# A change to a kernel

A Trainium2 kernel in raw Bass. Each change is traced through the code before it is run; then its result is given, and at the end why.

## The kernel

This version passes the check below. Parts that the changes do not touch are left out, as marked.

~~~python
import numpy as np
import concourse.bass as bass
from concourse import mybir
from contextlib import ExitStack
F32 = mybir.dt.float32
BF16 = mybir.dt.bfloat16
F16 = mybir.dt.float16
U32 = mybir.dt.uint32
U8 = mybir.dt.uint8
ACT = mybir.ActivationFunctionType
ALU = mybir.AluOpType
AX = mybir.AxisListType
P = 128
BATCH, T, D = 2, 2048, 256
N = BATCH * T
BLK = 512
NBLK = N // BLK
BPB = T // BLK
# ... lines 19 to 28 left out
NEG = -1e30
ST_T = T // P
NH = BATCH * HEADS
VW = 32
OC = VD + 1
DI = 512
CT = DI // P
NS = 16
# ... lines 37 to 51 left out
class Chain:
    def __init__(self, eng, sem, per_turn=0):
        self.eng, self.sem, self.per, self.n, self.base = eng, sem, per_turn, 0, 0
    def turn(self, base):
        self.base, self.n = base, 0
# ... lines 57 to 59 left out
    def wait(self):
        self.eng.wait_ge(self.sem, self.base + self.n + CREDIT)
    def after(self, ins):
        self.mark(ins)
        self.wait()
    def end(self):
        assert self.n == self.per, (self.n, self.per)
def phase_norm_qkv(nc, io, keep, dram):
    with ExitStack() as ctx:
        sb = lambda name, shape, dt=F32: ctx.enter_context(nc.sbuf_tensor(name, shape, dt))
        ps = lambda name, shape, dt=F32: ctx.enter_context(nc.psum_tensor(name, shape, dt))
# ... lines 71 to 73 left out
        BANKS = 3
        ITEMS = [("q", 0), ("q", 1), ("g", 0), ("u", 0), ("g", 1), ("u", 1),
                 ("q", 2), ("q", 3), ("g", 2), ("u", 2), ("g", 3), ("u", 3)]
        PER = len(ITEMS)
        assert PER % BANKS == 0
# ... lines 79 to 88 left out
        before = sb("before", [P, P])
# ... lines 90 to 100 left out
        parts = sb("parts", [P, 2, 3, BLK], BF16)
# ... lines 102 to 113 left out
        count = sb("count", [P, E])
# ... lines 115 to 130 left out
        psR = [ps(f"psRa{s}", [P, BLK]) for s in range(BANKS)]
# ... lines 132 to 154 left out
        ring_free = [sem(f"a_ring_free{s}") for s in range(BANKS)]
# ... lines 156 to 168 left out
        def item(b, kind, x):
            at = PER * b + ITEMS.index((kind, x))
            return at, at % BANKS
        @block.sync
        def _(sp):
# ... lines 174 to 186 left out
            def store(n, f):
# ... lines 188 to 191 left out
                for x in range(3):
                    sp.dma_start(rows[b, maps, x, :, q * BLK:(q + 1) * BLK], parts[:, f % 2, x])\
# ... lines 194 to 218 left out
        def _(pool):
            c = Chain(pool, pchain)
            c.after(pool.memset(keep["ident"][:], 0.0))
            c.after(pool.affine_select(out=keep["ident"][:], in_=keep["ident"][:], compare_op=ALU.not_equal, fill=1.0,
                                       base=0, pattern=[[-1, P]], channel_multiplier=1))
            c.mark(pool.iota(iota_u[:, 0:E], pattern=[[1, E]], base=0, channel_multiplier=0))
            c.mark(pool.iota(iota_u[:, E:E + NT], pattern=[[P, NT]], base=0, channel_multiplier=0))
            c.mark(pool.iota(iota_u[:, E + NT:], pattern=[[1, RT]], base=0, channel_multiplier=0))
# ... lines 227 to 231 left out
            pool.affine_select(out=before[:], in_=before[:], compare_op=ALU.is_gt, fill=0.0, base=0,
                               pattern=[[1, P]], channel_multiplier=-1).then_inc(consts, 1)
# ... lines 234 to 241 left out
        def _(dve):
            c = Chain(dve, dchain)
            def statistics(n):
# ... lines 245 to 252 left out
                dve.tensor_scalar(rstd[:], mv[:, :, 1], EPS, None, ALU.add).then_inc(stats_ready, 1)
# ... lines 254 to 263 left out
            def choose(n):
                dve.wait_ge(l_done, n + 1 + CREDIT)
                dve.wait_ge(sig_ready, n + 1 + CREDIT)
                c.after(dve.tensor_tensor(sel[:], psL, beta[:].unsqueeze(1).to_broadcast([P, TPB, E]), ALU.add))
# ... lines 268 to 283 left out
                c.after(dve.tensor_tensor(both[:], hot[:, 0], hot[:, 1], ALU.add))
                for j in range(TPB):
                    ins = dve.tensor_tensor(seen[:, j + 1], seen[:, j], both[:, j], ALU.add)
# ... lines 287 to 289 left out
            def cut(n, f):
                s = f % 2
                at, bank = item(n, "q", f)
                dve.wait_ge(ring_free[bank], at // BANKS + 1 + CREDIT)
                dve.wait_ge(parts_out[s], 96 * n + f // 2 * 48 + CREDIT)
                c.after(dve.tensor_copy(parts[:, s, 0], qf[:, s]))
                c.after(dve.tensor_tensor(rest[:], qf[:, s], parts[:, s, 0], ALU.subtract))
                c.after(dve.tensor_copy(parts[:, s, 1], rest[:]))
                c.after(dve.tensor_tensor(rest[:], rest[:], parts[:, s, 1], ALU.subtract))
                dve.tensor_copy(parts[:, s, 2], rest[:]).then_inc(parts_ready[s], 1)
                dve.wait_ge(parts_ready[s], 2 * n + f // 2 + 1 + CREDIT)
            def place_rows(n):
                dve.wait_ge(ranked, n + 1 + CREDIT)
                c.after(dve.tensor_tensor(place[:], psK, region[:].unsqueeze(1).to_broadcast([P, TPB, E]), ALU.add))
# ... lines 304 to 309 left out
                c.after(dve.tensor_reduce(picked[:].rearrange("p w k j -> p (w k j)"),
                                          pick[:].rearrange("p w k j e -> p (w k j) e"), AX.X, ALU.add))
# ... lines 312 to 317 left out
            def hidden(n, m):
                gate_at, gate_bank = item(n, "g", m)
                dve.wait_ge(ring_free[gate_bank], gate_at // BANKS + 1 + CREDIT)
# ... lines 321 to 324 left out
                dve.tensor_tensor(hT[:, m], sg[:, m % 2], psR[bank][:], ALU.mult)\
                   .then_inc(ring_free[bank], 1)
            def tables():
                dve.wait_ge(ranked, NBLK + 1 + CREDIT)
                c.after(dve.tensor_copy(count[:], psK[:, 0]))
                c.mark(dve.tensor_tensor(tail_f[:], count[:], region[:], ALU.add))
                c.mark(dve.tensor_tensor(wide[:, :, 0:NT], count[:].unsqueeze(2).to_broadcast([P, E, NT]),
# ... lines 332 to 334 left out
                c.after(dve.tensor_reduce(tiles[:], wide[:, :, 0:NT], AX.X, ALU.add))
# ... lines 336 to 339 left out
                c.after(dve.tensor_reduce(ends[:], wide2[:, :, 0:E], AX.X, ALU.add))
                c.after(dve.tensor_tensor(starts[:], ends[:], tiles[:], ALU.subtract))
                c.after(dve.scalar_tensor_tensor(out=shift[:], in0=starts[:], scalar=-float(P), in1=region[:],
                                                 op0=ALU.mult, op1=ALU.add))
                routed = iota_t[:, 0:RT].unsqueeze(1).to_broadcast([P, E, RT])
                c.mark(dve.tensor_tensor(wide, routed, starts[:].unsqueeze(2).to_broadcast([P, E, RT]), ALU.is_ge))
# ... lines 346 to 349 left out
                c.after(dve.tensor_reduce(table_f[:, 0], wide2.rearrange("p e t -> p t e"), AX.X, ALU.add))
                c.after(dve.scalar_tensor_tensor(out=wide2, in0=routed, scalar=float(P),
                                                 in1=shift[:].unsqueeze(2).to_broadcast([P, E, RT]),
                                                 op0=ALU.mult, op1=ALU.add))
                c.after(dve.tensor_tensor(wide2, wide, wide2, ALU.mult))
                c.mark(dve.tensor_reduce(table_f[:, 1], wide2.rearrange("p e t -> p t e"), AX.X, ALU.add))
# ... lines 356 to 360 left out
                c.after(dve.tensor_reduce(yshift[:], pickall, AX.X, ALU.add))
                c.after(dve.tensor_tensor(yslot_f[:], keep["slot"][:].rearrange("p b k -> p (b k)"), yshift[:],
                                          ALU.subtract))
                c.after(dve.tensor_scalar(keep["yslot"][:].rearrange("p b k -> p (b k)"), yslot_f[:], float(N), None,
                                          ALU.add))
# ... lines 366 to 388 left out
        def _(act):
# ... lines 390 to 413 left out
            def copy_rows(n, f):
# ... lines 415 to 418 left out
                act.activation(qf[:, s], psR[bank][:], ACT.Copy, scale=(1.0 / HD if f < 2 else 1.0))\
                   .then_inc(ring_free[bank], 1)
            def gate(n, m):
                at, bank = item(n, "g", m)
                act.wait_ge(ring_full, at + 1 + CREDIT)
                if MT * n + m >= 2:
                    before_at, before_bank = item(n - (m < 2), "u", (m + 2) % MT)
                    act.wait_ge(ring_free[before_bank], before_at // BANKS + 1 + CREDIT)
                act.activation(sg[:, m % 2], psR[bank][:], ACT.Silu).then_inc(ring_free[bank], 1)
# ... lines 428 to 457 left out
        def _(pe):
# ... lines 459 to 482 left out
            def product(n, kind, x):
                at, bank = item(n, kind, x)
                if at >= BANKS:
                    pe.wait_ge(ring_free[bank], at // BANKS + CREDIT)
# ... lines 487 to 490 left out
                for k in range(KD):
# ... lines 492 to 495 left out
                    ins = pe.matmul(psR[bank][:], w, xnT[n % 2][:, k], start=(k == 0), stop=(k == KD - 1))
# ... lines 497 to 511 left out
            def down(n):
                at, bank = item(n, "u", MT - 1)
                pe.wait_ge(ring_free[bank], at // BANKS + 1 + CREDIT)
# ... lines 515 to 551 left out
def max_items():
    diag = [tuple((i, i // TPB, P * (n + 1)) for i in range(n, ST_T, TPB)) for n in range(TPB)]
    masked = [diag[0], diag[1][:2], diag[1][2:]] + [(one,) for group in diag[2:] for one in group]
    full = [((i, ch, BLK),) for i in range(ST_T) for ch in range(i // TPB)]
    order = sorted([((n + 0.5) / len(part), part is full, n) for part in (masked, full) for n in range(len(part))])
    return [(a, (full if plain else masked)[n], not plain) for at, plain, n in order for a in range(2)]
def phase_experts(nc, io, keep, dram):
    with ExitStack() as ctx:
        sb = lambda name, shape, dt=F32: ctx.enter_context(nc.sbuf_tensor(name, shape, dt))
        ps = lambda name, shape, dt=F32: ctx.enter_context(nc.psum_tensor(name, shape, dt))
# ... lines 562 to 564 left out
        HALF = P // 2
        BIG = 1024
# ... lines 567 to 585 left out
        pmax = keep["pmax"]
        ITEMS = max_items()
        NEXT = TPB * BPB + 1
# ... lines 589 to 617 left out
        def known(i, lo, hi=RT):
# ... lines 619 to 627 left out
            def load(i, s):
                row = sp.value_load(at(keep["table"][0:1, 1], i), min_val=0, max_val=E * REG - P)
                if known(i, 2):
                    sp.wait_ge(x_turned, i - 1 + CREDIT)
                sp.dma_start(x[:, s], dram["rows"][bass.ds(row, P), :]).then_inc(x_in[s], 16)
            def store(i, s):
                sp.wait_ge(y_ready, i + 1 + CREDIT)
                rows = slice(N + i * P, N + (i + 1) * P) if isinstance(i, int) else bass.ds(i * P + N, P)
                sp.dma_start(dram["y"][rows, :], y[:, s]).then_inc(y_out[s], 16)
            def step(i, s):
                if known(i + 1, 0):
                    load(i + 1, 1 - s)
                if known(i - 4, 0):
                    store(i - 4, s)
            load(0, 0)
            for w, name in enumerate(("lq1", "lk1", "lq2", "lk2")):
                sp.dma_start(lam_in[:, w, :], io[name].partition_broadcast(P)).then_inc(lam_load, 16)
            steps(sp, step, 0, RT + 3)
            for s in range(2):
                sp.wait_ge(y_out[s], 16 * (RT // 2) + CREDIT)
        @block.gpsimd
        def _(pool):
            c = Chain(pool, early_made)
            c.wait()
            for n in range(RING):
                for a in range(2):
                    c.mark(pool.memset(kslabs[n][HALF * a + 32:HALF * a + HALF, :], 1.0))
            c.wait()
            q_rows = dram["q"].rearrange("b n x d t -> (b n) x d t")
            k_rows = dram["k"].rearrange("b n x d t -> (b n) x d t")
            for n in range(SLABS):
                for a in range(2):
                    row, lo = 2 * n + a, HALF * a
                    for at_, count, part in ((0, 3, 0), (3, 2, 1), (5, 1, 2)):
                        pool.dma_start(qslabs[n][lo + at_ * HD:lo + (at_ + count) * HD, :],
                                       q_rows[row, part].unsqueeze(0).to_broadcast([count, HD, T])).then_inc(early_in, 16)
                    for at_, count in ((0, 3), (3, 2), (5, 1)):
                        pool.dma_start(kslabs[n][lo + at_ * HD:lo + (at_ + count) * HD, :],
                                       k_rows[row, 0:count].rearrange("x d t -> (x d) t")).then_inc(early_in, 16)
            for a in range(2):
                c.after(pool.memset(qz[a][:], 0.0))
            for a in range(2):
                row, lo = a, HALF * a
                for at_, count, part in ((0, 3, 0), (3, 2, 1), (5, 1, 2)):
                    pool.dma_start(qz[a][lo + at_ * HD:lo + (at_ + count) * HD, :],
                                   q_rows[row, part].unsqueeze(0).to_broadcast([count, HD, T])).then_inc(early_in, 16)
            c.after(pool.memset(ident_m[:], 0.0))
            c.after(pool.memset(mask_m[:], 0.0))
            c.after(pool.affine_select(out=ident_m[:], in_=ident_m[:], compare_op=ALU.not_equal, fill=1.0, base=0,
                                       pattern=[[-1, P]], channel_multiplier=1))
            c.after(pool.affine_select(out=mask_m[:], in_=mask_m[:], compare_op=ALU.is_ge, fill=NEG, base=0,
                                       pattern=[[-1, P]], channel_multiplier=1))
# ... lines 680 to 685 stand in the diff
                for part in range(2):
                    c.after(pool.affine_select(out=ident_b[rows, part], in_=ident_b[rows, part], compare_op=ALU.not_equal,
                                               fill=1.0, base=HALF * part, pattern=[[-1, P]], channel_multiplier=1))
                    c.mark(pool.affine_select(out=mask_q[rows, part], in_=mask_q[rows, part], compare_op=ALU.is_ge,
                                              fill=NEG, base=0, pattern=[[-1, HALF]], channel_multiplier=1))
                c.wait()
                c.after(pool.affine_select(out=ident_b[rows, 1], in_=ident_b[rows, 1], compare_op=ALU.is_ge,
                                           fill=1.0, base=BIG * last - HALF, pattern=[[1, P]], channel_multiplier=-BIG))
                c.after(pool.affine_select(out=ident_b[rows, 1], in_=ident_b[rows, 1], compare_op=ALU.not_equal,
                                           fill=0.0, base=BIG * last + P - 1, pattern=[[-1, P]], channel_multiplier=-BIG))
                c.after(pool.affine_select(out=mask_q[rows, 1], in_=mask_q[rows, 1], compare_op=ALU.is_ge,
                                           fill=NEG, base=last - 1, pattern=[[0, HALF]], channel_multiplier=-1))
            c.wait()
            for odd in range(2):
                c.after(pool.affine_select(out=fold[:], in_=fold[:], compare_op=ALU.not_equal, fill=1.0,
                                           base=-VW * odd, pattern=[[-2 * VW, 2], [-1, OC]], channel_multiplier=1))
        @block.scalar
        def _(act):
            def step(i, s):
                if known(i, 0):
                    act.wait_ge(gu_done, i + 1 + CREDIT)
                    if known(i, 2):
                        act.wait_ge(h_ready, i - 1 + CREDIT)
                    act.activation(sg[:, s], psG[:, s], ACT.Silu).then_inc(sg_ready, 1)
                if known(i - 1, 0):
                    act.wait_ge(h_turned, i + CREDIT)
                    if known(i - 1, 2):
                        act.wait_ge(d_done, i - 2 + CREDIT)
                    act.copy(hT[:, 1 - s].rearrange("p m t -> p (m t)"), psH[:].rearrange("p m t -> p (m t)"))\
                       .then_inc(hT_ready, 1)
            steps(act, step, 0, RT)
        @block.vector
        def _(dve):
            def take_max(i, slot):
                for x in items_at(i, slot):
                    a, parts, masked = ITEMS[x]
                    i_, ch, w = parts[0]
                    count, lo = len(parts), BPB * i_ + ch
                    if x == 0:
                        dve.wait_ge(max_free, 1 + CREDIT)
                    dve.wait_ge(max_full, x + 1 + CREDIT)
                    dve.tensor_reduce(pmax[:, a].rearrange("p i c -> p (i c)")[:, lo:lo + (count - 1) * NEXT + 1:NEXT],
                                      psM[:, 0:count * w].rearrange("p (n w) -> p n w", w=w), AX.X, ALU.max)\
                       .then_inc(max_free, 1)
            lc = Chain(dve, lam_step)
            dve.wait_ge(lam_load, 64 + CREDIT)
            lv = lam_in[:].rearrange("p (m w) d -> p m w d", w=2)
            lc.after(dve.tensor_tensor(lam_w[:], lv[:, :, 0], lv[:, :, 1], ALU.mult))
            lc.after(dve.tensor_reduce(lam_s[:], lam_w[:], AX.X, ALU.add))
            dve.memset(pmax[:], NEG).then_inc(max_free, 1)
            def step(i, s):
                take_max(i, 0)
# ... lines 738 to 756 left out
        def _(pe):
            pe.wait_ge(keep["moe_w"], 16 * 3 * E)
            def max_product(i, slot):
                for x in items_at(i, slot):
                    a, parts, masked = ITEMS[x]
# ... lines 762 to 765 left out
                    for m, (i_, ch, w) in enumerate(parts):
                        ins = pe.matmul(psM[:, m * w:(m + 1) * w], qz[a][:, i_ * P:(i_ + 1) * P],
                                        kslabs[0][:, ch * BLK:ch * BLK + w], start=(m == 0), stop=not masked,
                                        skip_group_check=True)
                    if masked:
                        w = parts[0][2]
                        dst = psM[:, 0:len(parts) * w].rearrange("p (m w) -> p m w", w=w)
                        ins = pe.matmul(dst[:, :, w - P:w], ident_m[:], mask_m[:].unsqueeze(1).to_broadcast([P, len(parts), P]),
# ... lines 774 to 826 left out
        (keep["k2"][:], io["k2"].rearrange("(k p) f -> p k f", p=P)),
        (keep["wp"][:], io["w_proj"].rearrange("(k p) n -> p k n", p=P)),
    ]
    half = P // 2
    for i in range(2):
        for p in range(CT // 2):
            rows = slice(DI + p * 2 * P + i * P, DI + p * 2 * P + (i + 1) * P)
            got.append((keep["raw_in"][half * i:half * i + half, CT + 2 * p:CT + 2 * p + 2],
                        io["in_proj"][rows].rearrange("(j q) d -> q j d", q=half)))
    for c in range(CT):
        for i in range(2):
            at = (c - c % 2 + i) * P + c % 2 * half
            got.append((keep["raw_out"][:, :, c * P + i * half:c * P + (i + 1) * half],
                        io["out_proj"][:, at:at + half].rearrange("(k r) q -> r k q", r=P)))
    for n, name in enumerate(("conv_b", "dt_b", "D_skip")):
        for c in range(CT):
            got.append((keep["vec"][:, n, c:c + 1], io[name][c * P:(c + 1) * P].unsqueeze(1)))
    for n, name in enumerate(("s0", "s1", "s2")):
        got.append((keep["scal"][:, n:n + 1], io[name].partition_broadcast(P)))
    for g in range(P // VD):
        got.append((keep["gamma"][g * VD:(g + 1) * VD, :], io["gamma"].unsqueeze(1)))
    return got
def phase_attention(nc, io, keep, dram):
    with ExitStack() as ctx:
        sb = lambda name, shape, dt=F32: ctx.enter_context(nc.sbuf_tensor(name, shape, dt))
        ps = lambda name, shape, dt=F32: ctx.enter_context(nc.psum_tensor(name, shape, dt))
        sems = []
        sem = lambda name: credited(ctx, nc, sems, name)
        STEPS, ITEMS = score_steps(), max_items()
        NSTEP, NITEM = len(STEPS), len(ITEMS)
        TOTAL = NH * NSTEP
        BUFS = 8
        RING = 4
        BANKS = 3
        LAG = 4
        FOLD = LAG + 3
        POST = FOLD + 3
        TURN = 2
        AHEAD = 0.26
        END = TOTAL + POST + 1
        LAST = [max(k for k, s in enumerate(STEPS) if s[0] == c) for c in range(BPB)]
        DIAG = [k for k, (c, st, off, first) in enumerate(STEPS) if st >= TPB * c]
        MIX = 3
        GATHER, MIX_AT = TPB * 3 + 1, TPB * 6 + 1
        HALF = P // 2
        KM = 6 * HD
        KS = KM + 3
        NEXT = TPB * BPB + 1
        SLABS = 2
        ident_b, mask_q, fold, lam_s = (keep[x] for x in ("ident_b", "mask_q", "fold", "lam_s"))
        pmax = keep["pmax"]
        kslab = keep["kslabs"]
# ... lines 879 to 884 stand in the diff
        mpart = sb("mpart", [2 * ST_T, 3, P], BF16)
        ov = [sb(f"ov{s}", [P, BLK]) for s in range(2)]
        o = sb("o_head", [P, 2, ST_T, 2, OC])
        rs = sb("rs", [P, ST_T, 2])
        rl = sb("rl", [P, ST_T])
        o1 = sb("o1", [P, ST_T, VD])
        o2 = sb("o2", [P, ST_T, VD])
        mix_x = [sb(f"mix_x{s}", [P, D]) for s in range(MIX)]
        mix_f = [sb(f"mix_f{s}", [P, D]) for s in range(MIX)]
        routed = [sb(f"routed{s}", [P, 2, D]) for s in range(2)]
        mix_w = sb("mix_w", [P, 2, D])
        mix_s = sb("mix_s", [P, D])
        lam_e = sb("lam_e", [P, 2])
        lam = sb("lam", [P, 2])
        psS = [ps(f"psS{s}", [P, 2, BLK]) for s in range(2)]
        psR = [ps(f"psR{s}", [P, BLK]) for s in range(BANKS)]
        psV = ps("psVo", [P, BLK])
        lam_step = sem("b_lam_step")
        setup = sem("b_setup")
        slab_in = [sem(f"b_slab_in{u}") for u in range(RING)]
        mrow_in = sem("b_mrow_in")
        scores_done = sem("b_scores_done")
        prob_ready = sem("b_prob_ready")
        prob_masked = sem("b_prob_masked")
        pv_done = sem("b_pv_done")
        ov_ready = sem("b_ov_ready")
        ring_full = sem("b_ring_full")
        ring_free = [sem(f"b_ring_free{s}") for s in range(BANKS)]
        nmax_ready = sem("b_nmax_ready")
        mchain = sem("b_mchain")
        mpart_ready = sem("b_mpart_ready")
        rs_chain = sem("b_rs_chain")
        rs_ready = sem("b_rs_ready")
        pchain = sem("b_pchain")
        v_ready = sem("b_v_ready")
        post_done = sem("b_post_done")
        mix_in = [sem(f"b_mix_in{s}") for s in range(MIX)]
        gathered = [ctx.enter_context(nc.semaphore(f"b_gathered{s}")) for s in range(2)]
        mix_step = sem("b_mix_step")
        mix_out = sem("b_mix_out")
        started = sem("b_started")
        block = ctx.enter_context(nc.Block())
        q_rows = dram["q"].rearrange("b n x d t -> (b n) x d t")
        k_rows = dram["k"].rearrange("b n x d t -> (b n) x d t")
        v_rows = keep["v"][:].rearrange("p b h s d -> p (b h) s d")
        o_rows = keep["o"]
        def place_items():
            spans = [2 * (BLK - off) + 110 for c, st, off, first in STEPS]
            costs = [sum(w for i, ch, w in parts) + 100 for a, parts, masked in ITEMS]
            late, early, done = [[] for _ in STEPS], [[] for _ in STEPS], 0
            for x, cost in enumerate(costs):
                at = (done + cost / 2) / sum(costs) - AHEAD
# ... lines 937 to 962 left out
        PLACE = {fill: at for at, fill in enumerate(START + [x for fills in FILLS for x in fills])}
        def freed(eng, fill):
            at = PLACE[fill]
            eng.wait_ge(ring_free[at % BANKS], at // BANKS + 1 + CREDIT)
# ... lines 967 to 973 left out
        def _(sp):
            for s in sems:
                sp.sem_inc(s, CREDIT)
            def load(n):
# ... lines 978 to 980 left out
                for a in range(2):
# ... lines 982 to 987 left out
                    for at, count in ((0, 3), (3, 2), (5, 1)):
                        sp.dma_start(kslab[u][lo + at * HD:lo + (at + count) * HD, :],
                                     k_rows[row, 0:count].rearrange("x d t -> (x d) t")).then_inc(slab_in[u], 16)
# ... lines 991 to 1026 left out
        def _(pool):
# ... lines 1028 to 1045 left out
            def mask(n, k):
# ... lines 1047 to 1050 left out
                pool.affine_select(out=region, in_=region, compare_op=ALU.is_ge, fill=0.0, base=BLK * c + off - P * st,
                                   pattern=[[0, 2], [1, w]], channel_multiplier=-1).then_inc(prob_masked, 1)
# ... lines 1053 to 1069 left out
            def mix(n, step):
                x, f, g = mix_x[n % MIX], mix_f[n % MIX], routed[n % 2]
                if step == 0:
                    pool.wait_ge(mix_in[n % MIX], 32 * (n // MIX + 1) + CREDIT)
                    pool.wait_ge(mix_step, 4 * n + CREDIT)
                    pool.tensor_tensor(mix_s[:], x[:], f[:], ALU.add).then_inc(mix_step, 1)
# ... lines 1076 to 1079 left out
                elif step == 2:
                    pool.wait_ge(mix_step, 4 * n + 2 + CREDIT)
                    pool.tensor_tensor(mix_s[:], mix_s[:], mix_w[:, 0], ALU.add).then_inc(mix_step, 1)
                else:
                    pool.wait_ge(mix_step, 4 * n + 3 + CREDIT)
                    pool.tensor_tensor(x[:], mix_s[:], mix_w[:, 1], ALU.add).then_inc(mix_step, 1)
# ... lines 1086 to 1101 left out
                    if c == BPB - 1:
                        combine(m)
        @block.scalar
        def _(act):
            act.wait_ge(started, CREDIT)
            act.activation(lam_e[:], lam_s[:], ACT.Exp).then_inc(lam_step, 1)
            def exponentials(g):
                off = STEPS[g % NSTEP][2]
                act.wait_ge(scores_done, g + 1 + CREDIT)
                if g >= BUFS:
                    act.wait_ge(pv_done, g - BUFS + 1 + CREDIT)
                act.activation(prob[g % BUFS][:, :, off:BLK], psS[g % 2][:, :, off:BLK], ACT.Exp).then_inc(prob_ready, 1)
            def copy_sum(n, c):
                act.wait_ge(pv_done, NSTEP * n + LAST[c] + 1 + CREDIT)
                act.copy(ov[c % 2][:], psV[:]).then_inc(ov_ready, 1)
            def copy_fold(n, c):
                at = PLACE[("fold", n, c)]
                act.wait_ge(ring_full, at + 1 + CREDIT)
                if n >= 2:
                    act.wait_ge(post_done, n - 1 + CREDIT)
                act.copy(o[:, n % 2, TPB * c:TPB * c + TPB].rearrange("p i a d -> p (i a d)"),
                         psR[at % BANKS][:, 0:TPB * 2 * OC]).then_inc(ring_free[at % BANKS], 1)
            def copy_max(n):
                at = PLACE[("turn", n, 0)]
                act.wait_ge(ring_full, at + 1 + CREDIT)
                act.wait_ge(mpart_ready, n + CREDIT)
                act.copy(mT[:], psR[at % BANKS][0:2 * ST_T, 0:P]).then_inc(ring_free[at % BANKS], 1)
            copy_max(0)
            for g in range(END):
                if g < TOTAL:
                    exponentials(g)
                for kind, n, c in FILLS[g]:
                    if kind == "fold":
                        copy_fold(n, c)
                    if kind == "turn":
                        copy_max(n)
                for n, c in sums_at(g, LAG):
                    copy_sum(n, c)
        @block.vector
        def _(dve):
            lc = Chain(dve, lam_step)
            dve.wait_ge(lam_step, 1 + CREDIT)
            lc.n += 1
            lc.after(dve.tensor_tensor(lam[:, 0:1], lam_e[:, 0:1], lam_e[:, 1:2], ALU.subtract))
            lc.after(dve.tensor_scalar(lam[:, 1:2], lam[:, 0:1], LAMBDA_INIT, None, ALU.add))
            for u in range(2):
                lc.mark(dve.memset(vaug[u][:, :, VD + 1:VW], 0.0))
                ins = dve.memset(vaug[u][:, :, VD:VD + 1], 1.0)
                if u == 0:
                    lc.mark(ins)
            ins.then_inc(setup, 1)
            def take_max(n, x):
# ... lines 1154 to 1164 stand in the diff
                if n:
                    for x in range(NITEM - BANKS, NITEM):
                        freed(dve, ("max", n, x))
                if n:
                    dve.wait_ge(mpart_ready, n + CREDIT)
                dve.tensor_reduce(nmax[:], pmax[:].rearrange("p a i c -> p (a i) c"), AX.X, ALU.max, negate=True)\
                   .then_inc(nmax_ready, 1)
            def weights(n):
                freed(dve, ("fold", n, BPB - 1))
                dve.wait_ge(post_done, n + CREDIT)
                dve.reciprocal(rs[:], o[:, n % 2, :, :, VD]).then_inc(rs_chain, 1)
                dve.wait_ge(rs_chain, n + 1 + CREDIT)
                dve.tensor_scalar(rl[:], rs[:, :, 1], lam[:, 1:2], None, ALU.mult).then_inc(rs_ready, 1)
            def fills(got):
                for kind, n, x in got:
                    if kind == "max":
                        take_max(n, x)
                        if x == NITEM - 1:
                            whole_max(n)
            whole_max(0)
            fills(START)
            for g in range(END):
                fills(FILLS[g])
                for n, c in sums_at(g, POST):
                    if c == BPB - 1:
                        weights(n)
        @block.tensor
        def _(pe):
            pe.wait_ge(started, CREDIT)
            def take(fill):
                at = PLACE[fill]
                if at >= BANKS:
                    pe.wait_ge(ring_free[at % BANKS], at // BANKS + CREDIT)
                return psR[at % BANKS]
            def max_products(n, x):
                a, parts, masked = ITEMS[x]
                u, rows = n % RING, slice(HALF * a, HALF * a + KM)
                dst = take(("max", n, x))
                if x == 0:
                    if n < SLABS:
                        pe.wait_ge(keep["early_in"], 384 + 96)
                    else:
                        pe.wait_ge(slab_in[u], 192 * (n // RING + (u >= SLABS)) + CREDIT)
                for m, (i, ch, w) in enumerate(parts):
# ... lines 1209 to 1219 stand in the diff
                rows = slice(HALF * a, HALF * a + HALF)
                for part in range(2):
                    lo = w - P + HALF * part
                    ins = pe.matmul(dst[:, :, lo:lo + HALF], ident_b[rows, part],
                                    mask_q[rows, part].unsqueeze(1).to_broadcast([HALF, len(parts), HALF]),
                                    start=False, stop=True, skip_group_check=True)
                ins.then_inc(ring_full, 1)
            def turn_max(n):
                pe.wait_ge(nmax_ready, n + 1 + CREDIT)
                dst = take(("turn", n, 0))
                pe.transpose(dst[0:2 * ST_T, 0:P], nmax[:], keep["ident"][:]).then_inc(ring_full, 1)
            def fold_sum(n, c):
                pe.wait_ge(ov_ready, BPB * n + c + 1 + CREDIT)
                dst = take(("fold", n, c))
                for i in range(TPB):
                    ins = pe.matmul(dst[:, i * 2 * OC:(i + 1) * 2 * OC], ov[c % 2][:, i * P:(i + 1) * P],
                                    fold[:].rearrange("p a d -> p (a d)"), start=True, stop=True)
                ins.then_inc(ring_full, 1)
            def fills(got):
                for kind, n, x in got:
                    if kind == "max":
                        max_products(n, x)
                        max_mask(n, x)
                    elif kind == "fold":
                        fold_sum(n, x)
                    else:
                        turn_max(n)
            def scores(g, order):
                n, k = g // NSTEP, g % NSTEP
                u = n % RING
                c, st, off, first = STEPS[k]
                if k == 0:
                    pe.wait_ge(mrow_in, 96 * (n + 1) + CREDIT)
                if g >= 2:
                    pe.wait_ge(prob_ready, g - 1 + CREDIT)
                for a in order:
                    rows = slice(HALF * a, HALF * a + KS)
                    ins = pe.matmul(psS[g % 2][:, a, off:BLK], kslab[u][rows, st * P:(st + 1) * P],
                                    qslab[u][rows, c * BLK + off:(c + 1) * BLK], start=True, stop=True)
                ins.then_inc(scores_done, 1)
            def value_products(g):
                n, k = g // NSTEP, g % NSTEP
                c, st, off, first = STEPS[k]
                pe.wait_ge(prob_ready, g + 1 + CREDIT)
                if k in DIAG:
                    pe.wait_ge(prob_masked, len(DIAG) * n + DIAG.index(k) + 1 + CREDIT)
                if st == 0:
                    pe.wait_ge(v_ready, n + 1 + CREDIT)
                    pe.wait_ge(ov_ready, BPB * n + c + CREDIT)
                for a in range(2):
                    lo = (2 * a + st % 2) * VW
                    ins = pe.matmul(psV[lo:lo + VW, off:BLK], vaug[n % 2][:, st, :], prob[g % BUFS][:, a, off:BLK],
# ... lines 1272 to 1288 left out
def phase_project(nc, io, keep, dram):
    with ExitStack() as ctx:
        sb = lambda name, shape, dt=F32: ctx.enter_context(nc.sbuf_tensor(name, shape, dt))
        ps = lambda name, shape, dt=F32: ctx.enter_context(nc.psum_tensor(name, shape, dt))
# ... lines 1293 to 1366 left out
        TURNED = turned()
# ... lines 1368 to 1400 left out
        def _(act):
# ... lines 1402 to 1423 left out
            def copy_weight(x):
                act.wait_ge(wt_full, x + 1 + CREDIT)
                parts, dst, cols = TURNED[x]
                src = psN[0:dst.shape[0], x % 2, 0:len(parts) * cols]
# ... lines 1428 to 1458 left out
        def _(dve):
            def head_squares(n):
                dve.wait_ge(sq_ready, n + 1 + CREDIT)
                dve.tensor_reduce(ss[:], sq[:], AX.X, ALU.add).then_inc(ss_ready, 1)
                dve.wait_ge(ss_ready, n + 1 + CREDIT)
                dve.tensor_scalar(var[:], ss[:], 1.0 / VD, EPS, ALU.mult, ALU.add).then_inc(var_ready, 1)
# ... lines 1465 to 1476 left out
            def residual(n):
# ... lines 1478 to 1482 left out
                dve.tensor_tensor(x1[n % 2][:], psO[n % 2][:], xf[n % XF][:], ALU.add).then_inc(x1_ready, 1)
# ... lines 1484 to 1494 left out
                dve.tensor_scalar(vare[:], mv[:, :, 1], EPS, None, ALU.add).then_inc(vare_ready, 1)
# ... lines 1496 to 1508 left out
            c.after(dve.tensor_scalar(sgn[:], scal[:], 0.0, None, ALU.is_ge))
            c.after(dve.tensor_scalar(sgn[:], sgn[:], 2.0, -1.0, ALU.mult, ALU.add))
# ... lines 1511 to 1520 left out
            c.mark(dve.tensor_scalar(keep["w2"][:], keep["k2"][:], 2.0, -1.0, ALU.mult, ALU.add))
# ... lines 1522 to 1531 left out
        def _(pe):
            def turn_weight(x):
                parts, dst, cols = TURNED[x]
                if x >= 2:
                    pe.wait_ge(wt_free, x - 1 + CREDIT)
                for m, raw in enumerate(parts):
# ... lines 1538 to 1578 left out
def phase_state_space(nc, io, keep, dram, out):
    with ExitStack() as ctx:
        sb = lambda name, shape, dt=F32: ctx.enter_context(nc.sbuf_tensor(name, shape, dt))
        ps = lambda name, shape, dt=F32: ctx.enter_context(nc.psum_tensor(name, shape, dt))
# ... lines 1583 to 1594 left out
        HALF = P // 2
# ... lines 1596 to 1661 left out
        def pieces(blk):
            plan = [[] for _ in range(UNITS)]
            def put(kind, e, at, cuts):
                done = 0
                for n, count in enumerate(cuts):
                    plan[at + n].append((kind, e, done, done + count))
                    done += count
# ... lines 1669 to 1696 left out
        def places():
            got, count, until = {}, [0, 0], [0, 0]
            def take(item, at, end):
                s = 0 if until[0] <= until[1] else 1
                count[s] += 1
                got[item], until[s] = (s, count[s]), max(end, at, until[s]) + 1
# ... lines 1703 to 1779 left out
        def _(pool):
# ... lines 1781 to 1783 left out
            for part in range(3):
                rows = slice(part * 2 * NS, (part + 1) * 2 * NS)
                ins = pool.affine_select(out=pick[rows], in_=pick[rows], compare_op=ALU.is_equal, fill=0.0, base=0,
                                         pattern=[[-1, 2 * NS]], channel_multiplier=1)
                c.after(ins) if part < 2 else c.mark(ins)
            def step_size(nb, c):
                pool.wait_ge(ln_ready, 2 * nb + c // PAIR + 1 + CREDIT)
                pool.tensor_tensor(dt_[:, c], dt_[:, c], cv[:, c % PAIR], ALU.add).then_inc(dt_ready, 1)
# ... lines 1792 to 2000 left out
        def _(dve):
# ... lines 2002 to 2017 left out
            def scan(g):
# ... lines 2019 to 2025 left out
                dve.tensor_tensor_scan(h[:, g % HR], a[:, g % AR], psU[g % 2][:],
                                       0.0 if blk % BPB == 0 else state[:, c, s:s + 1],
                                       ALU.mult, ALU.add).then_inc(h_ready, 1)
# ... lines 2029 to 2034 left out
            def sign_out(nb, f):
# ... lines 2036 to 2039 left out
                dve.scalar_tensor_tensor(out=r[:, 2 * f:2 * f + 2].rearrange("p j d -> p (j d)"),
                                         in0=psW[s][:], scalar=fac[:, 1:2],
                                         in1=x1[:, 2 * f:2 * f + 2].rearrange("p j d -> p (j d)"),
                                         op0=ALU.mult, op1=ALU.add).then_inc(free[s], 1)
            def add_out(nb, j):
# ... lines 2045 to 2047 left out
                dve.tensor_tensor(r[:, 2 * j:2 * j + 2].rearrange("p j d -> p (j d)"), psW[s][:],
                                  r[:, 2 * j:2 * j + 2].rearrange("p j d -> p (j d)"), ALU.add).then_inc(free[s], 1)
# ... lines 2050 to 2052 left out
            for c in BY_HAND:
# ... lines 2054 to 2057 left out
                c_hand.after(dve.tensor_scalar(dst, xc[:, c, 0:BLK], conv_w[:, c, 0:1], vec[:, 0, c:c + 1],
                                               ALU.mult, ALU.add))
                for tap in range(1, NTAP):
                    c_hand.after(dve.scalar_tensor_tensor(out=dst, in0=xc[:, c, tap:tap + BLK],
                                                          scalar=conv_w[:, c, tap:tap + 1], in1=dst,
                                                          op0=ALU.mult, op1=ALU.add))
# ... lines 2064 to 2197 left out
                    else:
                        sign_products(blk, kind, e, lo, hi)
                if g % PAIR == 0 and g > LAG:
                    add_states((g - LAG) // PAIR)
            for k in range(SPREADS - 2, SPREADS):
                add_states(k)
            for j in range(2):
                out_products(NBLK - 1, j, 0, OPS["out"])
def build(nc, io, out):
    with ExitStack() as ctx:
        scratch = lambda name, shape, dt=F32: nc.dram_tensor(name, shape, dt, kind="Internal").ap()
        dram = {
            "rows": scratch("rows_d", [E * REG, D]),
            "y": scratch("y_d", [TT * P, D]),
            "q": scratch("q_d", [BATCH, 2 * HEADS, 3, HD, T], BF16),
            "k": scratch("k_d", [BATCH, 2 * HEADS, 3, HD, T], BF16),
            "xf": scratch("xf_d", [N, D]),
            "x1": scratch("x1_d", [N, D]),
            "c_rows": scratch("c_rows_d", [2, NS, BLK]),
            "xn2T": scratch("xn2T_d", [KD, P, N]),
        }
        sb = lambda c, name, shape, dt=F32: c.enter_context(nc.sbuf_tensor(name, shape, dt))
        far = lambda name, shape, dt=F32: ctx.enter_context(nc.sbuf_tensor(name, shape, dt, side="right"))
        keep = {
            "ident": sb(ctx, "ident", [P, P]),
            "conv_w": sb(ctx, "conv_w", [P, CT, NTAP]),
            "vec": sb(ctx, "vec", [P, 3, CT]),
            "a_log": sb(ctx, "a_log", [P, CT, NS]),
            "a_neg": sb(ctx, "a_neg", [P, CT, NS]),
            "scal": sb(ctx, "scal", [P, 3]),
            "fac": sb(ctx, "fac", [P, 4]),
            "later_in": ctx.enter_context(nc.semaphore("later_in")),
            "x_in": ctx.enter_context(nc.semaphore("d_x_in")),
            "x1_in": ctx.enter_context(nc.semaphore("d_x1_in")),
            "moe_w": ctx.enter_context(nc.semaphore("moe_w")),
        }
        early = ExitStack()
        with ExitStack() as attn:
            keep["c"] = sb(attn, "c_all", [P, NBLK, 2 * TPB])
            keep["yslot"] = sb(attn, "yslot_all", [P, NBLK, 2 * TPB], I32)
            keep["v"] = sb(attn, "v_all", [P, BATCH, HEADS, ST_T, VD])
            with ExitStack() as moe:
                keep["hot"] = sb(moe, "hot_all", [P, NBLK, 2, TPB, E])
                keep["slot"] = sb(moe, "slot_all", [P, NBLK, 2 * TPB])
                keep["table"] = sb(moe, "table", [P, 2, RT], I32)
                keep["wg"] = sb(moe, "wg", [P, NE, KD, M])
                keep["wu"] = sb(moe, "wu", [P, NE, KD, M])
                keep["wd"] = sb(moe, "wd", [P, NE, M // P, D])
                phase_norm_qkv(nc, io, keep, dram)
                side = lambda name, shape, dt: early.enter_context(nc.sbuf_tensor(name, shape, dt, side="right"))
                keep["kslabs"] = [side(f"kslab{u}", [P, T], BF16) for u in range(4)]
                keep["qslabs"] = [side(f"qslab{u}", [P, T], BF16) for u in range(2)]
# ... lines 2250 to 2255 stand in the diff
                keep["early_in"] = early.enter_context(nc.semaphore("m_early_in"))
                phase_experts(nc, io, keep, dram)
            keep["o"] = sb(attn, "o_all", [P, NH, ST_T, VD])
            keep["raw_in"] = sb(attn, "raw_in", [P, ET, D])
            keep["raw_out"] = sb(attn, "raw_out", [P, KD, DI])
            keep["raw_x"] = sb(attn, "raw_x", [XD, DI])
            keep["raw_dt"] = sb(attn, "raw_dt", [P, CT, RANK])
            keep["k0"] = sb(attn, "k0", [P, 2 * KD, F1], U8)
            keep["k1"] = sb(attn, "k1", [P, FT, F1], U8)
            keep["k2"] = sb(attn, "k2", [P, FT, D], U8)
            keep["wp"] = sb(attn, "wp", [P, KD, D])
            keep["gamma"] = sb(attn, "gamma", [P, 1])
            phase_attention(nc, io, keep, dram)
            early.close()
            keep["winT"] = far("winT", [P, KD, 2 * DI])
            keep["woutT"] = far("woutT", [P, CT, D])
            keep["wxT"] = far("wxT", [P, CT, XD])
            keep["wdtT"] = far("wdtT", [RANK, DI])
            keep["w0"] = far("w0", [P, KD, F1], F16)
            keep["w1"] = far("w1", [P, FT, F1], F16)
            keep["w2"] = far("w2", [P, FT, D], F16)
            keep["skip"] = far("skip", [P, CT, P // 2])
            keep["taps"] = far("taps", [P, CT, NTAP, P])
            keep["xT"] = far("xT_s", [P, KD, BLK])
            keep["x1"] = far("x1_s", [P, TPB, D])
            phase_project(nc, io, keep, dram)
        phase_state_space(nc, io, keep, dram, out)
_SHORT = {
    "L0_attn_x": "x", "L0_attn_w_attn": "w_attn", "L0_attn_w_proj": "w_proj", "L0_attn_lambda_q1": "lq1",
    "L0_attn_lambda_q2": "lq2", "L0_attn_lambda_k1": "lk1", "L0_attn_lambda_k2": "lk2", "L0_attn_gamma": "gamma",
    "L0_ffn_gate_w": "gate_w", "L0_ffn_beta": "beta", "L0_ffn_gate_proj_w": "gate_proj", "L0_ffn_up_proj_w": "up_proj",
    "L0_ffn_down_proj_w": "down_proj", "L0_ffn_shared_gate_w": "shared_gate", "L0_ffn_shared_up_w": "shared_up",
    "L0_ffn_shared_down_w": "shared_down", "L1_attn_in_proj_w": "in_proj", "L1_attn_conv_w": "conv_w",
    "L1_attn_conv_b": "conv_b", "L1_attn_x_proj_w": "x_proj", "L1_attn_dt_proj_w": "dt_proj",
    "L1_attn_dt_proj_b": "dt_b", "L1_attn_A_log": "A_log", "L1_attn_D_skip": "D_skip", "L1_attn_out_proj_w": "out_proj",
    "L1_ffn_k0": "k0", "L1_ffn_k1": "k1", "L1_ffn_k2": "k2", "L1_ffn_s0": "s0", "L1_ffn_s1": "s1", "L1_ffn_s2": "s2",
}
def kernel(**inputs):
    import numpy as _np
    import concourse.bacc as _bacc
    from concourse import mybir as _mybir
    from concourse.bass_utils import run_bass_kernel_spmd as _run
    nc = _bacc.Bacc("TRN2", target_bir_lowering=False, num_devices=1)
    arrays, io = {}, {}
    for name, short in _SHORT.items():
        a = _np.ascontiguousarray(inputs[name])
        if a.ndim == 0:
            a = a.reshape(1)
        arrays[f"in_{name}_dram"] = a
        io[short] = nc.dram_tensor(f"in_{name}_dram", a.shape, _mybir.dt.from_np(a.dtype), kind="ExternalInput").ap()
    io["x"] = io["x"].rearrange("b t d -> (b t) d")
    out = nc.dram_tensor("out_0_dram", (BATCH, T, D), _mybir.dt.float32, kind="ExternalOutput").ap()
# ... lines 2308 to 2310 left out
~~~

## The check

Each version is built for the chip and then run in the instruction-level simulator with its race detector on. The run must end, and the outputs must be finite and agree with the reference within bounds. A version can fail by a data race, a semaphore race, a deadlock, NaN or inf, wrong values, a read of memory that it has not written, or a refusal by the build. The simulator fills memory that was never written with NaN and refuses most reads of bytes that still belong to an earlier tile.

## Change 1, to the kernel above

~~~diff
--- before.py
+++ after.py
@@ -680,6 +680,9 @@
             c.after(pool.memset(ident_b[:], 0.0))
             c.after(pool.memset(mask_q[:], 0.0))
             c.after(pool.memset(fold[:], 0.0))
+            c.after(pool.memset(keep["bias_d"][:], 0.0))
+            c.after(pool.affine_select(out=keep["bias_d"][:, BLK - P:BLK], in_=keep["bias_d"][:, BLK - P:BLK],
+                                       compare_op=ALU.is_ge, fill=NEG, base=0, pattern=[[-1, P]], channel_multiplier=1))
             for a in range(2):
                 rows = slice(HALF * a, HALF * a + HALF)
                 last = HALF - 1
@@ -879,6 +882,8 @@
         qslab = keep["qslabs"] + [sb(f"qslab{u}", [P, T], BF16) for u in range(SLABS, RING)]
         vaug = [sb(f"vaug{u}", [P, ST_T, VW]) for u in range(2)]
         prob = [sb(f"prob{s}", [P, 2, BLK]) for s in range(BUFS)]
+        bias_d = keep["bias_d"]
+        spare = [sb(f"spare{s}", [P, BLK]) for s in range(BANKS)]
         nmax = sb("nmax", [P, 2 * ST_T])
         mT = sb("mT", [2 * ST_T, P])
         mrest = sb("mrest", [2 * ST_T, 2, P])
@@ -1154,11 +1159,16 @@
                 a, parts, masked = ITEMS[x]
                 i, ch, w = parts[0]
                 count, lo = len(parts), BPB * i + ch
+                into = pmax[:, a].rearrange("p i c -> p (i c)")
                 at = PLACE[("max", n, x)]
                 if x == 0 and n:
                     dve.wait_ge(nmax_ready, n + CREDIT)
                 dve.wait_ge(ring_full, at + 1 + CREDIT)
-                dve.tensor_reduce(pmax[:, a].rearrange("p i c -> p (i c)")[:, lo:lo + (count - 1) * NEXT + 1:NEXT],
+                if masked and count == 1:
+                    dve.tensor_tensor_reduce(spare[at % BANKS][:, 0:w], psR[at % BANKS][:, 0:w], bias_d[:, BLK - w:BLK], 1.0, NEG,
+                                             ALU.add, ALU.max, into[:, lo:lo + 1]).then_inc(ring_free[at % BANKS], 1)
+                    return
+                dve.tensor_reduce(into[:, lo:lo + (count - 1) * NEXT + 1:NEXT],
                                   psR[at % BANKS][:, 0:count * w].rearrange("p (n w) -> p n w", w=w), AX.X, ALU.max)\
                    .then_inc(ring_free[at % BANKS], 1)
             def whole_max(n):
@@ -1209,11 +1219,11 @@
                     ins = pe.matmul(dst[:, m * w:(m + 1) * w], qslab[u][rows, i * P:(i + 1) * P],
                                     kslab[u][rows, ch * BLK:ch * BLK + w], start=(m == 0), stop=True,
                                     skip_group_check=True)
-                if not masked:
+                if not (masked and len(parts) > 1):
                     ins.then_inc(ring_full, 1)
             def max_mask(n, x):
                 a, parts, masked = ITEMS[x]
-                if not masked:
+                if not masked or len(parts) == 1:
                     return
                 w = parts[0][2]
                 dst = psR[PLACE[("max", n, x)] % BANKS][:, 0:len(parts) * w].rearrange("p (m w) -> p m w", w=w)
@@ -2250,6 +2260,7 @@
                 keep["ident_b"] = side("ident_b", [P, 2, P], BF16)
                 keep["mask_q"] = side("mask_q", [P, 2, P // 2], BF16)
                 keep["fold"] = side("fold", [P, 2, OC], F32)
+                keep["bias_d"] = side("bias_d", [P, BLK], F32)
                 keep["lam_in"] = side("lam_in", [P, 4, HD], F32)
                 keep["lam_s"] = side("lam_s", [P, 2], F32)
                 keep["pmax"] = side("pmax", [P, 2, ST_T, BPB], F32)
~~~

### Trace

1. The diff, hunk by hunk.
 - Hunk 1 (experts, Pool): a memset of `keep["bias_d"]` and an in-place `affine_select` on its last P columns, both on the `early_made` chain.
 - Hunk 2 (attention): alias `bias_d`, and `spare`, three [P, 512] fp32 SBUF tiles.
 - Hunk 3 (attention, Vector): `take_max` uses `tensor_tensor_reduce` for masked items with one part. It reads `psR[at % BANKS]` and `bias_d`, writes `spare[at % BANKS]` and one column of `pmax`, and increments `ring_free[at % BANKS]`.
 - Hunk 4 (attention, PE): `max_products` increments `ring_full` unless the item is masked with several parts; `max_mask` returns early for one part.
 - Hunk 5 (`build`): `bias_d` [P, 512] fp32 on the right side.

2. Which items change? `max_items` gives `diag[n]` with w = 128·(n+1) and i in n, n+4, n+8, n+12. `masked` holds `diag[0]` (4 parts, w 128), two halves of `diag[1]` (2 parts each, w 256), then 8 one-part groups from `diag[2:]`, with w 384 and 512. Each goes out for a = 0 and 1, so 16 items per head take the new branch. Full items have one part but masked is false, so they keep the old reduce.

3. Is the bias the same mask? The memset gives 0 in columns 0..511. `affine_select(... base=0, pattern=[[-1, P]], channel_multiplier=1)` with `is_ge` keeps 0 where p - j >= 0 and puts NEG where j > p, over columns 384..511. For w = 384 the operand is `bias_d[:, 128:512]`: 256 zeros, then the triangle. For w = 512 it is the whole tile. Item (i=6, ch=1, w=384) covers keys 512..895, and queries are 768..895, so the last 128 columns are the diagonal block. For i=15, ch=3, w=512 the keys are 1536..2047 and queries 1920..2047, again the last 128. The causal mask lines up.

4. Are the bias bytes written and ordered? The memset is under `c.after`, which increments `early_made` and waits before the select issues. The Trainium skill's "GPSIMD Engine Reference" says consecutive Pool instructions are no barrier between cores; here the wait stands between them. The select is also under `c.after`, so Pool waits for its completion before going on to the `for a` loop. The reader is in `phase_attention`, a later Block; Pool cannot leave the experts body before that wait has passed. The allocation precedes `phase_experts` and lives on `early`, closed only after `phase_attention`. No read of unwritten bytes.

5. Do two extra increments upset a wait on `early_made`? They come after the qz, `ident_m` and `mask_m` instructions, so every count reached up to there is unchanged. Pool's own waits use `c.n`, which counts the additions. The printed attention wait `pe.wait_ge(keep["early_in"], 384 + 96)` is on a different semaphore, raised by DMAs only. The experts PE wait is in the omitted lines 762 to 765; it could only be hurt if it counted instructions past the insertion, and what that PE loop uses (`qz`, `kslabs`, `ident_m`, `mask_m`) is all made before it.

6. Does `ring_full` still rise once per item? Unmasked: `not (masked and len(parts) > 1)` is true, one increment in `max_products`, and `max_mask` returns. Masked, several parts: none in products, one at the end of `max_mask`. Masked, one part: one in products, early return in `max_mask`. Each item gives exactly one, so `dve.wait_ge(ring_full, at + 1 + CREDIT)` is still met at its own item. No deadlock and no early pass: the increment sits on the last product, and for one part that is the only matmul. The Trainium skill's "TensorE: Matmul & The Clock Gate" has matmuls start and complete in program order.

7. Is the PSUM data complete and isolated? With one part, m = 0 gives `start=True, stop=True` over `dst[:, 0:w]`, with w at most 512 fp32, one bank. The Vector read is `psR[...][:, 0:w]`, precisely the written columns. PE's next take of that bank waits `ring_free[at % BANKS]` for `at // BANKS`, which the new instruction supplies once, as the old reduce did. No concurrent access of the bank follows.

8. Could successive writes of one `spare` tile race on Vector? Take bank 1: a use at `at` = 4 raises `ring_free[1]`; PE's take at 7 waits for it, issues its product and raises `ring_full`; Vector waits `ring_full` at 8 + CREDIT before any use at 7. If 7 is a fold or turn, its own release leads on to 10 in the same way. So the later write to `spare[1]` starts behind the completion of the earlier. At the head change and at the end the same ring counts run on, since `PLACE` numbers all heads. Nothing reads `spare`, and its writer covers all the bytes it touches.

9. Is `pmax` still written in full and in order? `into[:, lo:lo + 1]` with lo = `BPB * i + ch` is the flat (i, c) index; for i=6, ch=1 it is 25, the same address as the old slice with count 1. For i=15, ch=3 it is 63, the last of 64. Entries above the diagonal keep the NEG of `dve.memset(pmax[:], NEG)`. Before overwriting, item 0 of head n waits `nmax_ready` at n. `whole_max` waits through `freed` for the last three items; each bank's `ring_free` count covers all earlier items in that bank, so the new writes are behind it too. This assumes the increment marks completion of the accumulator output. The Trainium skill's "VectorE: DVE Perf Modes" calls an op with accumulator output two instructions; how the builder attaches the increment is not shown.

10. Is the new instruction legal? in0 is PSUM, in1 SBUF, out SBUF, accumulator SBUF, all fp32 and all starting at partition 0. The PSUM page allows one tensor input from PSUM, and there is exactly one. Two SBUF inputs in different quadrants do not occur. in0, in1 and out all have shape [128, w]. Arguments after in1 are 1.0, NEG, add, max, accumulator: scale 1 and initial value NEG. The result is max(NEG, score + bias). The diagonal key always has bias 0, so the maximum is a real finite score; masked columns give about -1e30, well inside fp32. The argument order cannot be confirmed from printed lines, though 1.0, NEG, then the two ops fit scale and initial value.

11. Does the result match the old way? Formerly the mask was added by `ident_b` times `mask_q` in PSUM, and now in fp32 on Vector; the row maximum over allowed keys is identical. `ident_b` and `mask_q` still serve the items with several parts. Head 0's maxima come from the experts phase through `ident_m`, untouched.

12. Space: `bias_d` adds 2048 bytes per partition in experts and attention, `spare` 6144 in attention. An attention estimate with HD 8, VD 16, HEADS 16: `v` and `o` 65,536; kslabs and all qslabs 32,768; `prob` 32,768; `vaug` 4096; the mix group 13,312; raw weights about 15 KiB; `ov` 4096, `o_head` 4352, remaining small tiles several KiB, `spare` and `bias_d` 8192. That is near 190,000 bytes before `k0` to `k2`, whose sizes F1 and FT are not printed; moderate values stay below about 208 KiB. The experts total cannot be formed, and its growth is small.

13. Weighing. The riskiest new access is the Vector read of `psR` with only the raw product in it, paired with the moved `ring_full`. It closes at `if not (masked and len(parts) > 1)` against the `len(parts) == 1` return. `spare` reuse closes through `ring_free` and `ring_full`. What remains is the builder's treatment of `tensor_tensor_reduce` and unseen sizes. The forecast is that the version passes.

Verdict before the run: it passes the check (chance of passing: 82 in 100).

### Result

The version passed the check.

## Why change 1 passed

A near version failed with a data race:

~~~text
RaceCondition: Single-core race (core 0)
WRITE(spare) without proper synchronization with prior op WRITE(spare) which is DVE instruction #880, but this WRITE is only synchronized with DVE instructions through #878.
Prior Instruction I-14368 : DVE TENSOR_TENSOR_REDUCE_ADD_MAX wait:S[b_ring_full]>=25 out=[dt.float32@spare_set:[[512, 128], [1, 384]], dt.float32@pmax_set+8:[[128, 128], [1, 1]]] in=[dt.float32@psR2_set:[[512, 128], [1, 384]], dt.float32@bias_d_set+128:[[512, 128], [1, 384]], -1000000000000000000000000000000, 1] isa_opcode=174 verify=True op_name=TENSOR_TENSOR_REDUCE_ADD_MAX rd1_en=True subdim=0 shape=CustomDveShape.TTSS imm2=0.0 row=1 perf_max=0 stateful=False 
[cut]
~~~

From that version to this one:

~~~diff
--- before.py
+++ after.py
@@ -884,5 +884,5 @@
         prob = [sb(f"prob{s}", [P, 2, BLK]) for s in range(BUFS)]
         bias_d = keep["bias_d"]
-        spare = sb("spare", [P, BLK])
+        spare = [sb(f"spare{s}", [P, BLK]) for s in range(BANKS)]
         nmax = sb("nmax", [P, 2 * ST_T])
         mT = sb("mT", [2 * ST_T, P])
@@ -1166,5 +1166,5 @@
                 dve.wait_ge(ring_full, at + 1 + CREDIT)
                 if masked and count == 1:
-                    dve.tensor_tensor_reduce(spare[:, 0:w], psR[at % BANKS][:, 0:w], bias_d[:, BLK - w:BLK], 1.0, NEG,
+                    dve.tensor_tensor_reduce(spare[at % BANKS][:, 0:w], psR[at % BANKS][:, 0:w], bias_d[:, BLK - w:BLK], 1.0, NEG,
                                              ALU.add, ALU.max, into[:, lo:lo + 1]).then_inc(ring_free[at % BANKS], 1)
                     return
~~~

The version holds most narrowly at the write of `spare`, an output nobody in the printed code reads. Masked one-part items stand in pairs in `ITEMS`, one for each `a`, and each writes `spare`; their exact ring places come from left-out lines. The line that keeps it right is `spare[at % BANKS]`, which ties the scratch tile to its PSUM bank. The next item of that bank has its product issued only after `pe.wait_ge(ring_free[at % BANKS], at // BANKS + CREDIT)`, met by the earlier reduce's own increment. Vector then waits `ring_full` at `at + 1 + CREDIT`. The earlier write is therefore complete, even when a fold or turn stands between.

The near version had one `spare` for all three banks. Its message names WRITE(spare) against a prior WRITE(spare), Vector instruction #880, a `TENSOR_TENSOR_REDUCE_ADD_MAX` with 384 columns from `psR2`, while the later write was synchronized only through #878. The ring orders a reduce behind its own bank's previous user, not behind the reduce just before it. The later instruction's id and bank are not printed.

The deciding rule comes from the message: two writes of the same bytes on one Vector queue need a completed semaphore wait or an explicit drain between them. The Trainium skill measures stale reads on one engine, but states no such case for two writes nobody reads.

On a chip. No chip run of this version is shown, and a pass in the simulator leaves that open.

The trace in hindsight. The forecast was right. Step 8 decided it: a use at 4 raises `ring_free[1]`, the product at 7 waits for it, and Vector waits `ring_full` at 8 + CREDIT. The counts hold: 16 one-part masked items, flat indices 25 and 63, 384 + 96 DMA credits. Step 5 rested partly on left-out lines, step 10 on a guessed argument order, and step 12 on guessed HD, VD and HEADS and on unprinted F1 and FT. The pass settles, for build and simulator, the space, the operand order and the increment covering the accumulator output. Step 13 ranked the `psR` read as riskiest; the near run shows the `spare` reuse was the closer edge. No second fault was named.

To carry over. When a Vector instruction gains a throwaway output, check that writes to it are ordered by a wait or an explicit drain like any other: in a ring of PSUM banks, a scratch tile per bank inherits the bank's order, while one shared tile does not.
